# A change to a kernel

A Trainium2 kernel in raw Bass. Each change is traced through the code before it is run; then its result is given, and at the end why.

## The inputs

From the reference program:

~~~python
kernel_name = 'mk_macaron_d1_jaxref_r8_15e8fd'
_drawn_inputs = setup_inputs
def setup_inputs(seed: int=0):
    np.random.seed(seed)
    _w = jnp.asarray
    def _L0_attn_setup():
        import jax, jax.numpy as jnp
        import numpy as np
        D_MODEL = 128
        N_HEADS = 16
        WINDOW = 32
        SEQ = 512
        BATCH = 1
        NEG_INF = -1e+30
        key = jax.random.key(seed)
        ks = jax.random.split(key, 5)
        scale = 0.02
        inp = {'x': jax.random.normal(ks[0], (BATCH, SEQ, D_MODEL), jnp.float32)}
        for i, name in enumerate(['Wq', 'Wk', 'Wv', 'Wo']):
            inp[name] = jax.random.normal(ks[1 + i], (D_MODEL, D_MODEL), jnp.float32) * scale
        for name in ['bq', 'bk', 'bv', 'bo']:
            inp[name] = jnp.zeros((D_MODEL,), jnp.float32)
        return inp
    _L0_attn_in = _L0_attn_setup()
    def _L0_ffn_setup():
        import jax, jax.numpy as jnp
        import numpy as np
        D_MODEL = 128
        D_FF = 512
        NUM_EXPERTS = 8
        key = jax.random.key(seed)
        ks = jax.random.split(key, 8)
        scale_in = 1.0 / np.sqrt(D_MODEL)
        scale_ff = 1.0 / np.sqrt(D_FF)
        x = jax.random.normal(ks[0], (4, 256, D_MODEL), dtype=jnp.float32)
        gate_w = jax.random.uniform(ks[1], (NUM_EXPERTS, D_MODEL), jnp.float32, -scale_in, scale_in)
        gate_b = jax.random.uniform(ks[2], (NUM_EXPERTS,), jnp.float32, -scale_in, scale_in)
        expert_bias = jnp.zeros((NUM_EXPERTS,), dtype=jnp.float32)
        w1 = jax.random.uniform(ks[3], (NUM_EXPERTS, D_MODEL, D_FF), jnp.float32, -scale_in, scale_in)
        b1 = jax.random.uniform(ks[4], (NUM_EXPERTS, D_FF), jnp.float32, -scale_in, scale_in)
        w2 = jax.random.uniform(ks[5], (NUM_EXPERTS, D_FF, D_MODEL), jnp.float32, -scale_ff, scale_ff)
        b2 = jax.random.uniform(ks[6], (NUM_EXPERTS, D_MODEL), jnp.float32, -scale_ff, scale_ff)
        return {'x': x, 'gate_w': gate_w, 'gate_b': gate_b, 'expert_bias': expert_bias, 'w1': w1, 'b1': b1, 'w2': w2, 'b2': b2}
    _L0_ffn_in = _L0_ffn_setup()
    _d = {'L0_attn_x': _L0_attn_in['x'], 'L0_attn_Wq': _L0_attn_in['Wq'], 'L0_attn_bq': _L0_attn_in['bq'], 'L0_attn_Wk': _L0_attn_in['Wk'], 'L0_attn_bk': _L0_attn_in['bk'], 'L0_attn_Wv': _L0_attn_in['Wv'], 'L0_attn_bv': _L0_attn_in['bv'], 'L0_attn_Wo': _L0_attn_in['Wo'], 'L0_attn_bo': _L0_attn_in['bo'], 'L0_ffn_gate_w': _L0_ffn_in['gate_w'], 'L0_ffn_gate_b': _L0_ffn_in['gate_b'], 'L0_ffn_expert_bias': _L0_ffn_in['expert_bias'], 'L0_ffn_w1': _L0_ffn_in['w1'], 'L0_ffn_b1': _L0_ffn_in['b1'], 'L0_ffn_w2': _L0_ffn_in['w2'], 'L0_ffn_b2': _L0_ffn_in['b2']}
    _x0 = _d['L0_attn_x']
    _d['L0_attn_x'] = jax.random.normal(jax.random.fold_in(jax.random.key(seed), 1), (16, 256, 128), dtype=_x0.dtype)
    del _x0
    return _d
def setup_inputs(seed=0):
    import zlib
    import numpy as np
    out = dict(_drawn_inputs(seed))
    spreads = {'L0_attn_bq': (0.0, 0.8),
     'L0_attn_bk': (0.0, 0.8),
     'L0_attn_bv': (0.0, 0.301),
     'L0_attn_bo': (0.0, 0.1),
     'L0_ffn_expert_bias': (0.0, 0.1)}
    factors = {'L0_attn_Wq': 8.0, 'L0_attn_Wk': 8.0, 'L0_attn_Wv': 3.79}
    for name, (base, spread) in spreads.items():
        noise = np.random.default_rng([zlib.crc32(name.encode()), seed]).standard_normal(out[name].shape)
        drawn = base * np.exp(spread * noise) if base else spread * noise
        out[name] = jnp.asarray(drawn.astype(out[name].dtype))
    for name, factor in factors.items():
        out[name] = (out[name] * factor).astype(out[name].dtype)
    return out
~~~

## The kernel

This version passes the check below. Parts that the changes do not touch are left out, as marked.

~~~python
from contextlib import ExitStack
import numpy as np
import concourse.bass as bass
from concourse import mybir
F32 = mybir.dt.float32
BF16 = mybir.dt.bfloat16
I32 = mybir.dt.int32
ALU = mybir.AluOpType
ACT = mybir.ActivationFunctionType
AX = mybir.AxisListType
P = 128
BATCH, SEQ, D = 16, 256, 128
HEADS, HD, WINDOW = 16, 8, 32
EXPERTS, DFF = 8, 512
# ... lines 15 to 17 left out
TILES = TOKENS // P
HALF_TILES = TILES // 2
HALF_TOKENS = TOKENS // 2
GROUP = 4
GATES0 = TILES // GROUP
def gates(I):
    return (I + 1) * GATES0 // 2 if I < 2 else GATES0 + (I - 1) * BATCH // 2
FTILES = (HALF_TOKENS + EXPERTS * (P - 1)) // P
FLOOPS, FREST = divmod(FTILES, 4)
assert FREST == 3
EBITS = 3
EDIGITS = 24 // EBITS
EWORDS = -(-FTILES // EDIGITS)
FC = DFF // P
QB = 32
# ... lines 33 to 45 stand in the diff
def constants():
    c = np.zeros((P, N_CONSTS), np.float32)
    def put(name, a):
        at, n = CONSTS[name]
        c[:, at:at + n] = np.broadcast_to(a, (P, n))
    p = np.arange(P)
    q, k = (p % QB)[:, None], np.arange(2 * QB)[None, :]
    allowed = np.where(k < QB, k > q, k - QB <= q)
    block = np.where(allowed, 0.0, NEG)
    no_previous = np.where(allowed & (k >= QB), 0.0, NEG)
    put("ident", np.eye(P))
# ... lines 57 to 63 stand in the diff
    put("tile_steps", (P * np.arange(HALF_TILES))[None, :])
    put("earlier_expert", (e[None, :] < e[:, None]).reshape(1, -1))
    put("tile_number", np.arange(EWORDS * EDIGITS)[None, :])
# ... lines 67 to 72 left out
def wait(eng, sem, value):
    if isinstance(value, int) and value <= 0:
        return
    eng.wait_ge(sem, value)
# ... lines 77 to 90 left out
        top = self.words[1:]
# ... lines 92 to 105 left out
        self.eng, self.sem, self.base, self.k = eng, sem, 0, 0
    def then(self, ins):
        self.k += 1
        ins.then_inc(self.sem, 1)
        self.eng.wait_ge(self.sem, self.base + self.k)
# ... lines 111 to 115 left out
def macaron(nc, x, Wq, bq, Wk, bk, Wv, bv, Wo, bo, gate_w, gate_b, expert_bias, w1, b1, w2, b2, consts, ids, out):
    with ExitStack() as ctx:
        def sb(name, shape, dt=F32):
            return ctx.enter_context(nc.sbuf_tensor(name, shape, dt))
        def sem(name):
            return ctx.enter_context(nc.semaphore(name))
        X = sb("X", [P, TILES, D])
        XN = sb("XN", [P, TILES, D])
# ... lines 124 to 128 left out
        WQ, WK, WV, WO = (sb(n, [P, D]) for n in ("WQ", "WK", "WV", "WO"))
        BQKV = sb("BQKV", [P, 3])
# ... lines 131 to 133 left out
        C = sb("C", [P, N_CONSTS])
        def const(name):
# ... lines 136 to 144 stand in the diff
        GN = sb("GN", [P, 2, GROUP, D])
        GT = sb("GT", [P, 2, GROUP * D])
        L = sb("L", [P, TILES, EXPERTS])
        L0 = sb("L0", [P, GROUP, EXPERTS])
# ... lines 149 to 176 left out
        ys = sb("ys", [P, 4, D])
        IDS = sb("IDS", [P, (HALF_TILES + FTILES) * ID_RUN], I32)
        token_of = sb("token_of", [P, FTILES, ID_RUN], I32)
        zeros = sb("zeros", [P, D])
# ... lines 181 to 198 stand in the diff
        ids_d = nc.dram_tensor("sorted_ids", [FTILES * P, ID_RUN], I32, kind="Internal").ap()
        y_d = nc.dram_tensor("y_by_token", [HALF_TOKENS + FTILES * P, D], F32, kind="Internal").ap()
        x_loaded = [sem(f"x_loaded{g}") for g in range(4)]
        w_gate = sem("w_gate_loaded")
        w_attention = sem("w_attention_loaded")
# ... lines 204 to 208 left out
        const_ready = sem("const_ready")
        bufs_zeroed = sem("bufs_zeroed")
        dve_step = sem("dve_step")
        norm_waits = sem("norm_waits")
# ... lines 213 to 216 left out
        x_mid = sem("x_after_ffn")
# ... lines 218 to 220 left out
        gn_ready = sem("gn_ready")
        gx_full = sem("gx_full")
        gt_ready = sem("gt_ready")
        gl_full = sem("gl_full")
        gl_done = sem("gl_done")
# ... lines 226 to 248 left out
        an_ready = sem("an_ready")
        at_full = sem("at_full")
        at_ready = sem("at_ready")
        qk_full = sem("qk_full")
        qk_ready = sem("qk_ready")
# ... lines 254 to 263 stand in the diff
        o_read = sem("o_read")
        N_GATE, N_ATTENTION = 5, 7
# ... lines 266 to 273 left out
        def store_out(eng, q):
            eng.wait_ge(dve_phase, 5 + q)
            o_t = out.rearrange("b s d -> (b s) d").rearrange("(t p) d -> p t d", p=P)
            eng.dma_start(o_t[:, 4 * q:4 * q + 4, :], X[:, 4 * q:4 * q + 4, :]).then_inc(out_stored, 16)
        @block.sync
        def _(sp):
# ... lines 280 to 303 left out
            def store(I, j, s):
                if I == 3:
                    return
                sp.wait_ge(y_ready, done(I * FTILES + j))
                sp.dma_start(ys_d[I % 2][bass.ds(j * P, P), :], ys[:, s, :]).then_inc(y_stored[s], 16)
            def begin_ffn(I):
                if I == 2:
                    for q in range(4):
                        sp.wait_ge(gathered[0][q], 64)
                if I == 3:
                    for s in range(4):
                        sp.wait_ge(y_scattered[s], ID_SCATTERS)
                    sp.dma_start(token_of[:], ids_d.rearrange("(j p) w -> p j w", p=P)).then_inc(token_of_loaded, 16)
                sp.wait_ge(scattered[I], 16 * HALF_TILES)
# ... lines 318 to 323 stand in the diff
                    for s in range(4):
                        load(I, i * 4 + 4 + s, s)
                        store(I, i * 4 + s, s)
                for j in range(FTILES - FREST - 4, FTILES):
                    if j + 4 < FTILES:
                        load(I, j + 4, j % 4)
                    if j == FTILES - 2 and I in (0, 2):
# ... lines 331 to 336 stand in the diff
            for s in range(4):
                sp.wait_ge(y_scattered[s], ID_SCATTERS + transfers(1, s, 4, 0))
            for q in range(4):
                rows = slice(q * 4 * P, (q + 1) * 4 * P)
                sp.dma_start(YG[:, HALF_TILES + 4 * q:HALF_TILES + 4 * q + 4, :],
                             y_d[rows, :].rearrange("(t p) d -> p t d", p=P)).then_inc(y_back[q], 16)
            sp.wait_ge(out_stored, 16 * 8)
        @block.gpsimd
# ... lines 345 to 360 stand in the diff
                        out=xs_d[I % 2], out_offset=bass.IndirectOffsetOnAxis(ap=slot[I][:, t:t + 1], axis=0),
                        in_=XN[:, (I % 2) * HALF_TILES + t, :], in_offset=None).then_inc(scattered[I], 16)
# ... lines 363 to 370 left out
            def rsqrt(first, n, norm):
                tiles = slice(first, first + n)
                pool.wait_ge(mv_ready, norm + 1)
                chain.then(pool.tensor_tensor(var_eps[:, tiles], mv[:, tiles, 1], eps[:, tiles], ALU.add))
                return pool.tensor_tensor(rstd[:, tiles], var_eps[:, tiles], minus_half[:, tiles], ALU.pow)
            def normalised(dst, b, k):
                pool.sem_inc(pool_waits, 1)
                chain.then(pool.tensor_tensor(dst, x_of(b), mv[:, k:k + 2, 0:1].broadcast_to([P, 2, D]), ALU.subtract))
                return pool.tensor_tensor(dst, dst, rstd[:, k:k + 2].unsqueeze(2).broadcast_to([P, 2, D]), ALU.mult)
            def x_of(b):
# ... lines 381 to 400 stand in the diff
                                       ALU.add).then_inc(bo_added, 1)
            for h in range(2):
# ... lines 403 to 410 stand in the diff
                        for q in range(4):
                            pool.wait_ge(gathered[I][q], 64)
                if b == FIRST_STEP:
# ... lines 414 to 436 left out
        def _(act):
# ... lines 438 to 444 left out
            def gate_turned(G, s, tile, n, bank):
                act.wait_ge(gn_ready, G + 1)
                nc.scalar.copy(XN[:, bass.ds(tile, n), :], GN[:, s, 0:n, :])
                act.wait_ge(gx_full, G + 1)
                act.wait_ge(gl_full, AHEAD + G - 1)
                nc.scalar.copy(GT[:, s, 0:n * D], PS[:, bank, 0:n * D]).then_inc(gt_ready, 1)
            def ffn(I):
# ... lines 452 to 488 left out
                relu(j + 2, 0, e.next(2))
                act.sem_inc(act_phase, 1)
# ... lines 491 to 539 stand in the diff
                gate_turned(G, G % 2, G * GROUP, GROUP, GATE_X_B[G % 2])
            act.wait_ge(w_ffn, 64)
            nc.scalar.mul(B2[:], B2[:], 0.5).then_inc(b2_halved, 1)
            act.sem_inc(act_phase, 1)
# ... lines 544 to 549 stand in the diff
            ffn(3)
# ... lines 551 to 553 left out
        def _(dve):
            chain = Chain(dve, dve_step)
            e = Experts(dve, "dve")
            for c in (w1_ready, hb_ready, y_ready, gl_done):
                dve.sem_inc(c, AHEAD)
            for s in range(4):
                dve.sem_inc(y_stored[s], 16)
            def prepare_constants():
                def repeated(name, n):
                    return const(name).unsqueeze(1).broadcast_to([P, n, 2 * QB])
# ... lines 564 to 574 stand in the diff
                dve.sem_inc(norm_waits, 1)
                for t in range(k, k + n):
                    last = nc.vector.bn_aggr(mv[:, t, :], stats[:, t, :])
                return last
            def tile_statistics(tile, k):
                return nc.vector.bn_stats(stats[:, k, :], X[:, bass.ds(tile, 1), :].rearrange("p o d -> p (o d)"))
            def half_statistics(h):
                for t in range(HALF_TILES):
                    tile = h * HALF_TILES + t
                    if tile % (TILES // 4) == 0:
                        dve.wait_ge(x_loaded[tile // (TILES // 4)], 16)
                        dve.sem_inc(norm_waits, 1)
                    last = nc.vector.bn_stats(stats[:, tile, :], X[:, tile, :])
                chain.then(last)
                statistics(h * HALF_TILES, HALF_TILES).then_inc(mv_ready, 1)
            def gate_norm(G):
                dve.wait_ge(gt_ready, AHEAD + G - 1)
                for t in range(GROUP):
                    tile = G * GROUP + t
# ... lines 594 to 603 stand in the diff
                                        ALU.add).then_inc(gl_done, 1)
            def route(I, meanwhile=lambda: None):
                shape = [P, HALF_TILES, EXPERTS]
                logits = L[:, (I % 2) * HALF_TILES:(I % 2 + 1) * HALF_TILES, :]
                dve.wait_ge(gl_done, AHEAD + gates(I))
# ... lines 609 to 635 left out
                    r_ge[:], const("tile_number").unsqueeze(2).broadcast_to([P, EWORDS * EDIGITS, EXPERTS]),
# ... lines 637 to 688 left out
                add_b2(j + 2, 2, FLOOPS, e.next(2))
# ... lines 690 to 753 stand in the diff
            def ffn_ahead(I):
                def ahead():
                    dve.sem_inc(dve_phase, 1)
                    begin_ffn(I)
                return ahead
            for h in range(2):
                dve.wait_ge(rstd_ready, h + 1)
                first, end = h * GATES0 // 2, (h + 1) * GATES0 // 2
                gate_norm(first)
                gate_norm(first + 1)
                for G in range(first, end):
                    if G + 2 < end:
                        gate_norm(G + 2)
                    dve.wait_ge(gl_done, AHEAD + G)
# ... lines 768 to 786 left out
            def first_half():
                for q in range(4):
                    dve.wait_ge(gathered[2][q], 64)
                    add_ffn(4 * q, 4).then_inc(dve_phase, 1)
            ffn(3, first_half)
            for q in range(4):
                dve.wait_ge(y_back[q], 16)
                add_ffn(HALF_TILES + 4 * q, 4).then_inc(dve_phase, 1)
        @block.tensor
        def _(pe):
            for c in (xt_full, ha_full, hb_full, y_full, gl_full):
# ... lines 798 to 812 stand in the diff
                pe.wait_ge(oh_ready, I + 1)
                pe.wait_ge(gl_done, AHEAD + gates(I))
# ... lines 815 to 818 left out
                for k in range(HALF_TILES):
                    last = mm(PS[:, BANK_DVE, P:P + EXPERTS], ones_b[:], oh[:, k * EXPERTS:(k + 1) * EXPERTS],
                              start=False, stop=(k == HALF_TILES - 1))
                last.then_inc(rank_full, 1)
            def ffn(I):
# ... lines 824 to 836 left out
                def down(j, s):
# ... lines 838 to 841 left out
                    for c in range(FC):
                        last = mm(PS[:, Y_B[s], 0:D], hT[:, s, c, :], w2s[:, s, c, :],
# ... lines 844 to 860 left out
                down(j + 2, 0)
# ... lines 862 to 952 stand in the diff
                first, end = h * GATES0 // 2, (h + 1) * GATES0 // 2
                for G in range(first, end + 1):
                    if G < end:
                        pe.wait_ge(gt_ready, AHEAD + G - 1)
                        gate_turn(G, G % 2, GROUP, GATE_X_B[G % 2])
                    if G > first:
                        pe.wait_ge(gl_done, AHEAD + G - 2)
# ... lines 960 to 969 left out
            def after_loop():
# ... lines 971 to 976 stand in the diff
            pe.wait_ge(act_phase, 4)
# ... lines 978 to 985 stand in the diff
def attention_schedule(eng, step, chain=None, steps=0, before=lambda b: None, after_loop=lambda: None,
                       after=lambda b: None, first=FIRST_STEP):
# ... lines 988 to 995 left out
    with eng.Fori(0, count) as i:
        if chain:
            chain.enter(i, 2 * steps)
        for s in range(2):
            step(i * 2 + (LOOP[0] + s), s, lambda k: True)
        if chain:
            chain.leave(count)
# ... lines 1003 to 1009 stand in the diff
        "L0_ffn_b1", "L0_ffn_w2", "L0_ffn_b2"]
# ... lines 1011 to 1028 left out
~~~

## The check

Each version is built for the chip and then run in the instruction-level simulator with its race detector on. The run must end, and the outputs must be finite and agree with the reference within bounds. A version can fail by a data race, a semaphore race, a deadlock, NaN or inf, wrong values, a read of memory that it has not written, or a refusal by the build. The simulator fills memory that was never written with NaN and refuses most reads of bytes that still belong to an earlier tile. The race detector takes semaphore waits and drains, with what follows from them, as order. Queue order serves between TensorE's matmuls and transposes, except in the row-tile case below; on another engine it does not order a compute instruction's write after an earlier compute instruction's read, whatever the distance. It also counts as data races, when nothing orders them, two engines on one PSUM bank and 32-partition quadrant, reads included; two matmuls from different row tiles of one tiling mode into one bank and quadrant; and two Pool instructions in which different Q7 cores both read or both write the same 16 partitions, the cores being counted from each operand's start partition. A wait on an engine's compute instruction covers its earlier compute instructions. Most reads of SBUF or PSUM bytes last written under another tensor's name are refused, padding included.

## Change 1, to the kernel above

~~~diff
--- before.py
+++ after.py
@@ -33,13 +33,15 @@
 NQB = SEQ // QB
 G4 = HEADS // 4
 KPAD = QB + SEQ
+VW = QB + 4
 SCALE = float(HD) ** -0.5
 AHEAD = 4
 CONSTS = {}
 _at = 0
-for _name, _n in (("ident", P), ("mask", 2 * QB), ("mask_first", 2 * QB), ("head_col", 4), ("head_row_bd", P),
+for _name, _n in (("ident", P), ("mask", 2 * QB), ("mask_first", 2 * QB), ("head_col", 4),
                   ("before", P), ("rank_down", EXPERTS), ("tile_steps", HALF_TILES),
-                  ("earlier_expert", EXPERTS * EXPERTS), ("tile_number", EWORDS * EDIGITS), ("digit", EDIGITS)):
+                  ("earlier_expert", EXPERTS * EXPERTS), ("tile_number", EWORDS * EDIGITS), ("digit", EDIGITS),
+                  ("repeated", P), ("previous", QB), ("quarter_col", 4)):
     CONSTS[_name] = (_at, _n)
     _at += _n
 N_CONSTS = _at
@@ -57,7 +59,9 @@
     put("mask", block)
     put("mask_first", no_previous)
     put("head_col", (p[:, None] // HD) % 4 == np.arange(4)[None, :])
-    put("head_row_bd", (p[None, :] // HD) % 4 == p[:, None] // QB)
+    put("repeated", p[None, :] % QB == (p % QB)[:, None])
+    put("previous", (p % QB)[:, None] > np.arange(QB)[None, :])
+    put("quarter_col", (p // QB)[:, None] == np.arange(4)[None, :])
     put("before", p[:, None] < p[None, :])
     e = np.arange(EXPERTS)
     put("rank_down", (EXPERTS - e)[None, :])
@@ -136,9 +140,8 @@
             at, n = CONSTS[name]
             return C[:, at:at + n]
         ident = const("ident")
-        ident_b = sb("ident_b", [P, P], BF16)
-        mask_b = sb("mask_b", [P, 512], BF16)
-        mask_first_b = sb("mask_first_b", [P, 512], BF16)
+        repeated_b = sb("repeated_b", [P, P], BF16)
+        mask_b = sb("mask_b", [P, NQB * 2 * QB], BF16)
         before_b = sb("before_b", [P, P], BF16)
         ones_b = sb("ones_b", [P, P], BF16)
         BQM = sb("BQM", [P, 4])
@@ -181,18 +184,21 @@
         AN = sb("AN", [P, 2, 2, D])
         AT = sb("AT", [P, 2, SEQ])
         QH = sb("QH", [P, 2, 4, SEQ])
-        KG = sb("KG", [P, 2, G4, KPAD])
-        VB = sb("VB", [P, 2, NQB, P])
-        top = sb("top", [P, 2, 16])
-        E = sb("E", [P, 2, 16 * 2 * QB])
-        PT = sb("PT", [P, 2, (NQB + 1) * 256])
-        rden = sb("rden", [P, SEQ])
-        ON = sb("ON", [P, SEQ])
+        KS = sb("KS", [P, 2, KPAD])
+        WVX = sb("WVX", [P, 4, 3, QB])
+        VB = sb("VB", [P, 2, NQB * 2 * G4, VW])
+        top = sb("top", [P, G4 * NQB])
+        E = sb("E", [P, 2, G4 * NQB, QB])
+        PT = sb("PT", [P, 2, G4 * NQB, QB])
+        PU = sb("PU", [P, 2, G4 * NQB, QB])
+        rden = sb("rden", [P, 2 * G4, 4])
+        ON = sb("ON", [P, 2, D])
         OT = sb("OT", [P, SEQ])
         PS = ctx.enter_context(nc.psum_tensor("PS", [P, 8, 512], F32))
         BANK_ACT, BANK_DVE = 6, 7
         GATE_X_B, GATE_L_B = (BANK_ACT, 0), (BANK_DVE, 1)
-        ND = (4, 5)
+        TURN_B, QK_B, V_B, O_B = 4, 5, 6, 7
+        LOGITS_AT = 2 * G4 * VW
         XT_B, HA_B, HB_B, Y_B = (0, 1), (2, 3), (4, 5), (6, 7)
         xs_d = [nc.dram_tensor(f"sorted_x{h}", [FTILES * P, D], F32, kind="Internal").ap() for h in range(2)]
         ys_d = [nc.dram_tensor(f"sorted_y{h}", [FTILES * P, D], F32, kind="Internal").ap() for h in range(2)]
@@ -254,10 +260,16 @@
         v_full = sem("v_full")
         v_ready = sem("v_ready")
         s_full = sem("scores_full")
+        s_half = sem("scores_of_previous_copied")
+        s_read = sem("scores_packed")
         s_ready = sem("scores_ready")
         e_ready = sem("exp_ready")
         pt_ready = sem("probs_turned")
+        pu_ready = sem("probs_of_previous")
         pv_full = sem("pv_full")
+        ot_full = sem("ot_full")
+        xn_copied = sem("xn_copied")
+        weights_turned = sem("value_weights_ready")
         on_ready = sem("normalised_ready")
         ot_ready = sem("ot_ready")
         o_full = sem("o_full")
@@ -318,6 +330,11 @@
                 sp.wait_ge(xt_full, done(I * FTILES - 1))
                 for s in range(4):
                     load(I, s, s)
+            def keep_normed():
+                with sp.Fori(0, BATCH // 2) as i:
+                    for s in range(2):
+                        sp.wait_ge(gn_ready, i * 2 + (GATES0 + s + 1))
+                        sp.dma_start(XN[:, bass.ds(i * 4 + 2 * s, 2), :], GN[:, s, 0:2]).then_inc(xn_copied, 16)
             begin_ffn(0)
             for I in range(4):
                 with sp.Fori(0, FLOOPS - 1) as i:
@@ -331,6 +348,7 @@
                         begin_ffn(I + 1)
                     store(I, j, j % 4)
                 if I == 1:
+                    keep_normed()
                     begin_ffn(2)
             for q in range(4):
                 store_out(sp, q)
@@ -345,16 +363,20 @@
         def _(pool):
             pool.memset(zeros[:], 0.0).then_inc(zeros_ready, 1)
             chain = Chain(pool, pool_step)
+            pool.sem_inc(xn_copied, 16 * AHEAD)
             pool.memset(ones_b[:], 1.0)
             pool.memset(eps[:], EPS)
             chain.then(pool.memset(minus_half[:], -0.5))
             pool.memset(VB[:], 0.0)
-            pool.memset(KG[:], 0.0).then_inc(bufs_zeroed, 1)
+            pool.memset(KS[:], 0.0).then_inc(bufs_zeroed, 1)
             def spread(k, n):
                 return range(HALF_TILES * k // n, HALF_TILES * (k + 1) // n)
             def scatter(I, tiles):
                 pool.wait_ge(slots_ready, I + 1)
-                pool.wait_ge(gt_ready, AHEAD + gates(I))
+                if I < 2:
+                    pool.wait_ge(gt_ready, AHEAD + gates(I))
+                else:
+                    pool.wait_ge(xn_copied, 16 * (AHEAD + gates(I) - GATES0))
                 pool.wait_ge(pads_zeroed[I % 2], 16)
                 for t in tiles:
                     pool.indirect_dma_start(
@@ -381,20 +403,27 @@
                 return X[:, bass.ds(b * 2, 2), :]
             def add_ffn(b):
                 pool.tensor_tensor(x_of(b), x_of(b), YG[:, bass.ds(b * 2, 2), :], ALU.add).then_inc(x_mid, 1)
+            def mask_previous(b, s):
+                pool.wait_ge(pt_ready, b + 1)
+                wait(pool, pv_full, b - 1)
+                pool.tensor_tensor(PU[:, s], PT[:, s], const("previous").unsqueeze(1).broadcast_to([P, G4 * NQB, QB]),
+                                   ALU.mult).then_inc(pu_ready, 1)
             def step(b, s, have):
-                if have(3) and not (isinstance(b, int) and b < 0):
-                    add_ffn(b + 3)
-                if not have(3) and not have(-1):
+                if have(-1):
+                    mask_previous(b - 1, 1 - s)
+                if have(4) and not (isinstance(b, int) and b < 0):
+                    add_ffn(b + 4)
+                if not have(3) and not have(-3):
                     return
-                chain.then(rsqrt(4 * s, 4, b + (2 - FIRST_STEP)))
-                if have(-1):
-                    pool.wait_ge(gt_ready, AHEAD + GATES0 + b - 2)
+                o = 1 - s
+                chain.then(rsqrt(4 * o, 4, b + (1 - FIRST_STEP)))
+                if have(-3):
+                    wait(pool, gx_full, GATES0 + b - 4 if have(-5) else 0)
+                    wait(pool, xn_copied, b * 16 if have(-5) else 0)
+                    normalised(GN[:, o, 0:2], b - 3, 4 * o + 2).then_inc(gn_ready, 1)
                 if have(3):
                     wait(pool, at_full, b + 2)
-                if have(-1):
-                    normalised(GN[:, 1 - s, 0:2], b - 1, 4 * s + 2).then_inc(gn_ready, 1)
-                if have(3):
-                    normalised(AN[:, 1 - s], b + 3, 4 * s).then_inc(an_ready, 1)
+                    normalised(AN[:, o], b + 3, 4 * o).then_inc(an_ready, 1)
                     pool.wait_ge(an_ready, b + 4)
                     pool.sem_inc(pool_waits, 1)
                     pool.tensor_tensor(x_of(b + 3), x_of(b + 3), BO[:].unsqueeze(1).broadcast_to([P, 2, D]),
@@ -403,8 +432,16 @@
                 rsqrt(h * HALF_TILES, HALF_TILES, h).then_inc(rstd_ready, 1)
             for I in range(2):
                 scatter(I, range(HALF_TILES))
+            pool.wait_ge(w_attention, 16 * N_ATTENTION)
+            pool.wait_ge(const_ready, 1)
+            wv = WV[:].rearrange("p (g r j) -> p r g j", r=4, j=HD)
+            for t, sign in enumerate((-1.0, 1.0, 1.0)):
+                for r in range(4):
+                    pool.tensor_scalar(WVX[:, r, t, :].rearrange("p (g j) -> p g j", j=HD), wv[:, r], sign, None, ALU.mult)
+            chain.then(pool.tensor_copy(VB[:, :, :, QB:VW].rearrange("p s m h -> p (s m) h"),
+                                        const("quarter_col").unsqueeze(1).broadcast_to([P, 2 * NQB * 2 * G4, 4])))
+            pool.sem_inc(weights_turned, 1)
             gather(0, range(HALF_TILES))
-            pool.wait_ge(w_attention, 16 * N_ATTENTION)
             def before(b):
                 for first, I in ((FIRST_STEP, 0), (LOOP[0], 1)):
                     if b == first:
@@ -491,49 +528,57 @@
             def at_copy(b, s):
                 act.wait_ge(at_full, b + 1)
                 wait(act, v_full, b - 1)
-                nc.scalar.copy(AT[:, s, :], PS[:, BANK_ACT, 0:SEQ]).then_inc(at_ready, 1)
+                nc.scalar.copy(AT[:, s, :], PS[:, TURN_B, 0:SEQ]).then_inc(at_ready, 1)
             def qk_copy(b, s):
                 act.wait_ge(qk_full, b + 1)
-                wait(act, s_full, 2 * b - 2)
+                wait(act, s_full, b - 1)
                 for h in range(4):
-                    nc.scalar.activation(QH[:, s, h, :], PS[:, BANK_ACT, 0:SEQ], ACT.Identity,
+                    nc.scalar.activation(QH[:, s, h, :], PS[:, QK_B, 0:SEQ], ACT.Identity,
                                          bias=BQM[:, h:h + 1], scale=const("head_col")[:, h:h + 1])
-                for g in range(G4):
-                    r = slice(32 * g, 32 * g + 32)
-                    last = nc.scalar.activation(KG[r, s, g, QB:KPAD], PS[r, BANK_ACT, SEQ:2 * SEQ], ACT.Identity,
-                                                bias=BQKV[r, 1:2])
-                last.then_inc(qk_ready, 1)
-            def exp(b, u):
-                act.wait_ge(s_ready, 2 * b + u + 1)
-                nc.scalar.activation(E[:, u, :], E[:, u, :], ACT.Exp, scale=SCALE).then_inc(e_ready, 1)
+                nc.scalar.activation(KS[:, s, QB:KPAD], PS[:, QK_B, SEQ:2 * SEQ], ACT.Identity,
+                                     bias=BQKV[:, 1:2]).then_inc(qk_ready, 1)
+            def copy_previous(b, s):
+                act.wait_ge(s_full, b + 1)
+                wait(act, pt_ready, b - 1)
+                nc.scalar.copy(E[:, s], PS[:, 0:G4, :].rearrange("p g (m w k) -> p (g m) w k", w=2, k=QB)[:, :, 0, :]
+                               ).then_inc(s_half, 1)
+            def exp(b, s):
+                act.wait_ge(s_ready, b + 1)
+                e2 = E[:, s].rearrange("p m k -> p (m k)")
+                nc.scalar.activation(e2, e2, ACT.Exp, scale=SCALE).then_inc(e_ready, 1)
+            def gate_copy(b, s, beside):
+                act.wait_ge(gx_full, GATES0 + b + 1)
+                if beside:
+                    act.wait_ge(ot_full, b + 3)
+                act.wait_ge(gl_full, AHEAD + GATES0 + b - 1)
+                nc.scalar.copy(GT[:, s, 0:2 * D], PS[:, TURN_B, SEQ:2 * SEQ]).then_inc(gt_ready, 1)
             def ot_bias(b):
-                act.wait_ge(on_ready, b + 1)
+                act.wait_ge(ot_full, b + 1)
                 wait(act, o_full, b)
-                nc.scalar.activation(OT[:], ON[:], ACT.Identity, bias=BQKV[:, 2:3]).then_inc(ot_ready, 1)
+                nc.scalar.activation(OT[:], PS[:, TURN_B, 0:SEQ], ACT.Identity, bias=BQKV[:, 2:3]).then_inc(ot_ready, 1)
             def values(b, s):
                 act.wait_ge(v_full, b + 1)
                 wait(act, pv_full, b - 1)
                 for r in range(4):
                     rows = slice(32 * r, 32 * r + 32)
-                    last = nc.scalar.copy(
-                        VB[rows, s].rearrange("p k (g r j) -> p (k g) r j", r=4, j=HD)[:, :, r, :],
-                        PS[rows, BANK_ACT, 2 * D:].rearrange("p (m j) -> p m j", j=HD))
+                    last = nc.scalar.copy(VB[rows, s, :, r * HD:(r + 1) * HD],
+                                          PS[rows, V_B, :].rearrange("p (m j) -> p m j", j=HD))
                 last.then_inc(v_ready, 1)
             def step(b, s, have):
                 if have(0):
-                    exp(b, 0)
-                if have(-2):
-                    gate_turned(GATES0 + b - 2, s, (b - 2) * 2, 2, BANK_ACT)
-                if have(1):
-                    values(b + 1, 1 - s)
-                if have(0):
-                    exp(b, 1)
+                    values(b, s)
                 if have(2):
                     at_copy(b + 2, s)
+                if have(1):
+                    copy_previous(b + 1, 1 - s)
+                if have(0):
+                    exp(b, s)
+                if have(2):
+                    qk_copy(b + 2, s)
+                if have(-3):
+                    gate_copy(b - 3, 1 - s, have(-1))
                 if have(-1):
                     ot_bias(b - 1)
-                if have(2):
-                    qk_copy(b + 2, s)
             act.wait_ge(const_ready, 1)
             act.wait_ge(bufs_zeroed, 1)
             for G in range(GATES0):
@@ -544,6 +589,7 @@
             ffn(0)
             ffn(1)
             act.wait_ge(w_attention, 16 * N_ATTENTION)
+            act.wait_ge(weights_turned, 1)
             attention_schedule(act, step)
             act.sem_inc(act_phase, 1)
             ffn(2)
@@ -564,11 +610,10 @@
                 def blocks(mask, at, n):
                     return mask[:, at * 2 * QB:(at + n) * 2 * QB].rearrange("p (m k) -> p m k", k=2 * QB)
                 dve.wait_ge(w_gate, 16 * N_GATE)
-                nc.vector.tensor_copy(ident_b[:], ident)
+                nc.vector.tensor_copy(repeated_b[:], const("repeated"))
                 nc.vector.tensor_copy(before_b[:], const("before"))
-                nc.vector.tensor_copy(blocks(mask_b, 0, 8), repeated("mask", 8))
-                nc.vector.tensor_copy(blocks(mask_first_b, 0, 4), repeated("mask_first", 4))
-                nc.vector.tensor_copy(blocks(mask_first_b, 4, 4), repeated("mask", 4))
+                nc.vector.tensor_copy(blocks(mask_b, 0, 1), repeated("mask_first", 1))
+                nc.vector.tensor_copy(blocks(mask_b, 1, NQB - 1), repeated("mask", NQB - 1))
                 nc.vector.tensor_scalar(BQM[:], const("head_col"), BQKV[:, 0:1], None,
                                         ALU.mult).then_inc(const_ready, 1)
             def statistics(k, n):
@@ -594,10 +639,10 @@
                     last = nc.vector.tensor_scalar(GN[:, G % 2, t, :], X[:, tile, :], mv[:, tile, 0:1],
                                                    rstd[:, tile:tile + 1], ALU.subtract, ALU.mult)
                 last.then_inc(gn_ready, 1)
-            def gate_logits(G, tile, n, bank):
+            def gate_logits(G, tile, n, bank, at=2 * D):
                 dve.wait_ge(gl_full, AHEAD + G + 1)
                 chain.then(nc.vector.tensor_tensor(
-                    L0[:, 0:n], PS[:, bank, 2 * D:2 * D + n * EXPERTS].rearrange("p (t e) -> p t e", t=n),
+                    L0[:, 0:n], PS[:, bank, at:at + n * EXPERTS].rearrange("p (t e) -> p t e", t=n),
                     GB[:, 0, :].unsqueeze(1).broadcast_to([P, n, EXPERTS]), ALU.add))
                 nc.vector.tensor_tensor(L[:, bass.ds(tile, n), :], L0[:, 0:n],
                                         GB[:, 1, :].unsqueeze(1).broadcast_to([P, n, EXPERTS]),
@@ -690,64 +735,67 @@
             def add_ffn(tile, n):
                 xt = X[:, tile:tile + n, :]
                 return nc.vector.tensor_tensor(xt, xt, YG[:, tile:tile + n, :], ALU.add)
-            def softmax(b, u):
-                sc = PS[:, 2 * u:2 * u + 2, :].rearrange("p k (m n) -> p (k m) n", n=2 * QB)
-                dve.wait_ge(s_full, 2 * b + u + 1)
-                chain.then(nc.vector.tensor_reduce(top[:, u, :], sc, AX.X, ALU.max))
-                nc.vector.tensor_tensor(E[:, u, :].rearrange("p (m n) -> p m n", n=2 * QB), sc,
-                                        top[:, u, :].unsqueeze(2).broadcast_to([P, 16, 2 * QB]),
+            def pack(b, s):
+                sc = PS[:, 0:G4, :].rearrange("p g (m w k) -> p (g m) w k", w=2, k=QB)
+                dve.wait_ge(s_half, b + 1)
+                nc.vector.tensor_tensor(E[:, s], E[:, s], sc[:, :, 1, :], ALU.max).then_inc(s_read, 1)
+            def subtract_max(b, s):
+                dve.wait_ge(s_read, b + 1)
+                dve.sem_inc(norm_waits, 1)
+                chain.then(nc.vector.tensor_reduce(top[:], E[:, s], AX.X, ALU.max))
+                nc.vector.tensor_tensor(E[:, s], E[:, s], top[:].unsqueeze(2).broadcast_to([P, G4 * NQB, QB]),
                                         ALU.subtract).then_inc(s_ready, 1)
-            def turn(b, s, u):
-                dve.wait_ge(e_ready, 2 * b + u + 1)
+            def turn(b, s):
+                dve.wait_ge(e_ready, b + 1)
                 wait(dve, pv_full, b - 1)
-                at = 4 * u * 256 + QB
-                dst = PT[:, s, :]
-                dst = bass.AP(dst.tensor, dst.offset + at, [dst.ap[0], [2 * QB, 16], [256 - QB, 2], [1, QB]])
-                nc.vector.transpose(dst, E[:, u, :].rearrange("p (m k n) -> p m k n", k=2, n=QB)).then_inc(pt_ready, 1)
-            def normalise(b, s):
+                nc.vector.transpose(PT[:, s], E[:, s]).then_inc(pt_ready, 1)
+            def normalise(b):
+                sums = PS[:, O_B, 0:2 * G4 * VW].rearrange("p (m w) -> p m w", w=VW)
                 dve.wait_ge(pv_full, b + 1)
-                chain.then(nc.vector.reciprocal(rden[:], PS[:, ND[s], SEQ:2 * SEQ]))
-                wait(dve, ot_ready, b)
-                nc.vector.tensor_tensor(ON[:], PS[:, ND[s], 0:SEQ], rden[:], ALU.mult).then_inc(on_ready, 1)
+                chain.then(nc.vector.reciprocal(rden[:], sums[:, :, QB:VW]))
+                wait(dve, ot_full, b)
+                nc.vector.tensor_tensor(ON[:].rearrange("p u (g h j) -> p (u g) h j", g=G4, j=HD),
+                                        sums[:, :, 0:QB].rearrange("p m (h j) -> p m h j", j=HD),
+                                        rden[:].unsqueeze(3).broadcast_to([P, 2 * G4, 4, HD]),
+                                        ALU.mult).then_inc(on_ready, 1)
             def residual(b):
                 dve.wait_ge(o_full, b + 1)
                 dve.wait_ge(bo_added, b + 1)
                 xt = X[:, bass.ds(b * 2, 2), :]
-                nc.vector.tensor_tensor(xt, xt, PS[:, BANK_DVE, 0:2 * D].rearrange("p (t n) -> p t n", t=2),
+                nc.vector.tensor_tensor(xt, xt, PS[:, O_B, 0:2 * D].rearrange("p (t n) -> p t n", t=2),
                                         ALU.add).then_inc(o_read, 1)
             def step(b, s, have):
                 if have(0):
-                    softmax(b, 0)
-                    softmax(b, 1)
-                if have(-1):
-                    normalise(b - 1, 1 - s)
+                    pack(b, s)
+                if have(-4):
+                    dve.wait_ge(gl_full, AHEAD + GATES0 + b - 3)
+                if have(-2):
+                    residual(b - 2)
+                if have(-4):
+                    gate_logits(GATES0 + b - 4, (b - 4) * 2, 2, O_B, LOGITS_AT)
                 if have(0):
-                    turn(b, s, 0)
-                if have(3):
-                    dve.wait_ge(x_mid, b + 4)
+                    subtract_max(b, s)
+                if have(4):
+                    dve.wait_ge(x_mid, b + 5)
                     dve.sem_inc(norm_waits, 1)
                     for t in range(2):
-                        last = tile_statistics((b + 3) * 2 + t, 4 * s + t)
-                if have(0):
-                    turn(b, s, 1)
+                        last = tile_statistics((b + 4) * 2 + t, 4 * s + t)
                 if have(-2):
-                    dve.wait_ge(gl_full, AHEAD + GATES0 + b - 1)
-                if have(-1):
-                    residual(b - 1)
-                if have(-2):
-                    gate_logits(GATES0 + b - 2, (b - 2) * 2, 2, BANK_DVE)
-                if have(-1):
-                    dve.wait_ge(o_read, b)
+                    dve.wait_ge(o_read, b - 1)
                     dve.sem_inc(norm_waits, 1)
                     for t in range(2):
-                        last = tile_statistics((b - 1) * 2 + t, 4 * s + 2 + t)
-                if have(3) or have(-1):
+                        last = tile_statistics((b - 2) * 2 + t, 4 * s + 2 + t)
+                if have(4) or have(-2):
                     chain.then(last)
-                    wait(dve, an_ready, min(b + 2, BATCH) if isinstance(b, int) else b + 2)
-                    if have(-3):
-                        dve.wait_ge(gn_ready, GATES0 + b - 2)
-                    first, end = 0 if have(3) else 2, 4 if have(-1) else 2
+                    wait(dve, an_ready, min(b + 3, BATCH) if isinstance(b, int) else b + 3)
+                    if have(-4):
+                        dve.wait_ge(gn_ready, GATES0 + b - 3)
+                    first, end = 0 if have(4) else 2, 4 if have(-2) else 2
                     statistics(4 * s + first, end - first).then_inc(mv_ready, 1)
+                if have(-1):
+                    normalise(b - 1)
+                if have(0):
+                    turn(b, s)
             half_statistics(0)
             half_statistics(1)
             prepare_constants()
@@ -798,15 +846,15 @@
                 pe.sem_inc(c, AHEAD)
             def mm(*a, **k):
                 return nc.tensor.matmul(*a, skip_group_check=True, **k)
-            def gate_turn(G, s, n, bank):
+            def gate_turn(G, s, n, bank, at=0):
                 pe.wait_ge(gn_ready, G + 1)
                 for t in range(n):
-                    last = nc.tensor.transpose(PS[:, bank, t * P:(t + 1) * P], GN[:, s, t, :], ident)
+                    last = nc.tensor.transpose(PS[:, bank, at + t * P:at + (t + 1) * P], GN[:, s, t, :], ident)
                 last.then_inc(gx_full, 1)
-            def gate_mm(G, s, n, bank):
+            def gate_mm(G, s, n, bank, at=2 * D):
                 pe.wait_ge(gt_ready, AHEAD + G + 1)
                 for t in range(n):
-                    last = mm(PS[:, bank, 2 * D + t * EXPERTS:2 * D + (t + 1) * EXPERTS], GT[:, s, t * P:(t + 1) * P],
+                    last = mm(PS[:, bank, at + t * EXPERTS:at + (t + 1) * EXPERTS], GT[:, s, t * P:(t + 1) * P],
                               GW[:], start=True, stop=True)
                 last.then_inc(gl_full, 1)
             def route(I):
@@ -862,91 +910,103 @@
             def turn_a(b, s):
                 pe.wait_ge(an_ready, b + 1)
                 for t in range(2):
-                    last = nc.tensor.transpose(PS[:, BANK_ACT, t * P:(t + 1) * P], AN[:, s, t, :], ident)
+                    last = nc.tensor.transpose(PS[:, TURN_B, t * P:(t + 1) * P], AN[:, s, t, :], ident)
                 last.then_inc(at_full, 1)
             def project_qk(b, s):
                 pe.wait_ge(at_ready, b + 1)
-                mm(PS[:, BANK_ACT, 0:SEQ], WQ[:], AT[:, s, :], start=True, stop=True)
-                mm(PS[:, BANK_ACT, SEQ:2 * SEQ], WK[:], AT[:, s, :], start=True, stop=True).then_inc(qk_full, 1)
+                mm(PS[:, QK_B, 0:SEQ], WQ[:], AT[:, s, :], start=True, stop=True)
+                mm(PS[:, QK_B, SEQ:2 * SEQ], WK[:], AT[:, s, :], start=True, stop=True).then_inc(qk_full, 1)
             def project_v(b, s):
-                pe.wait_ge(at_ready, b + 1)
                 for k in range(NQB):
+                    n = 3 if k + 1 < NQB else 2
                     for r in range(4):
-                        last = mm(PS[32 * r:32 * r + 32, BANK_ACT, 2 * D + k * 32:2 * D + (k + 1) * 32],
-                                  AT[:, s, k * QB:(k + 1) * QB],
-                                  WV[:].rearrange("p (g r j) -> p g r j", r=4, j=HD)[:, :, r, :],
-                                  start=True, stop=True)
+                        last = mm(PS[32 * r:32 * r + 32, V_B, 2 * k * QB:(2 * k + n) * QB],
+                                  AT[:, s, k * QB:(k + 1) * QB], WVX[:, r, 0:n, :].rearrange("p t c -> p (t c)"),
+                                  start=(k == 0), stop=True)
                 last.then_inc(v_full, 1)
-            def scores(b, s, u):
+            def scores(b, s):
                 pe.wait_ge(qk_ready, b + 1)
-                wait(pe, s_ready, 2 * b + u - 1)
-                for k in range(2):
-                    mask = mask_first_b if u == 0 and k == 0 else mask_b
-                    mm(PS[:, 2 * u + k, :], ident_b[:], mask[:], start=True, stop=False)
-                    for c in range(2):
-                        q = QB * (4 * u + 2 * k + c)
-                        for h in range(4):
-                            last = mm(PS[32 * h:32 * h + 32, 2 * u + k, 256 * c:256 * c + 256],
-                                      QH[:, s, h, q:q + QB], KG[:, s, :, q:q + 2 * QB], start=False, stop=True)
+                wait(pe, s_read, b)
+                for g in range(G4):
+                    r = slice(32 * g, 32 * g + 32)
+                    mm(PS[:, g, :], repeated_b[r, :], mask_b[r, :], start=True, stop=False)
+                for k in range(NQB):
+                    for g in range(G4):
+                        r = slice(32 * g, 32 * g + 32)
+                        last = mm(PS[:, g, 2 * k * QB:2 * (k + 1) * QB], QH[r, s, :, k * QB:(k + 1) * QB],
+                                  KS[r, s, k * QB:(k + 2) * QB], start=False, stop=True)
                 last.then_inc(s_full, 1)
-            def weigh(b, s, u):
-                pe.wait_ge(pt_ready, 2 * b + u + 1)
+            def weigh(b, s):
+                pe.wait_ge(pt_ready, b + 1)
+                pe.wait_ge(pu_ready, b + 1)
                 pe.wait_ge(v_ready, b + 1)
-                if u == 0:
-                    wait(pe, on_ready, b - 1)
-                for kb in (range(3) if u == 0 else range(3, NQB)):
-                    n = min(2 * QB, SEQ - kb * QB)
+                for u in range(2):
                     for g in range(G4):
-                        rhs = PT[:, s, (kb + 1) * 256 + g * 64:(kb + 1) * 256 + g * 64 + n]
-                        r = slice(32 * g, 32 * g + 32)
-                        mm(PS[r, ND[s], kb * QB:kb * QB + n], VB[:, s, kb, r], rhs, start=(kb == 0), stop=False)
-                        last = mm(PS[r, ND[s], SEQ + kb * QB:SEQ + kb * QB + n], bd_ones(g), rhs, start=False,
-                                  stop=True)
-                if u == 1:
-                    last.then_inc(pv_full, 1)
-            def bd_ones(g):
-                return const("head_row_bd")[:, 32 * g:32 * g + 32]
+                        at = (u * G4 + g) * VW
+                        for c in range(4):
+                            k = 4 * u + c
+                            last = mm(PS[32 * c:32 * c + 32, O_B, at:at + VW], PT[:, s, g * NQB + k, :],
+                                      VB[:, s, (2 * k + 1) * G4 + g, :], start=True, stop=(k == 0))
+                        for c in range(4):
+                            k = 4 * u + c
+                            if k:
+                                last = mm(PS[32 * c:32 * c + 32, O_B, at:at + QB], PU[:, s, g * NQB + k, :],
+                                          VB[:, s, 2 * k * G4 + g, 0:QB], start=False, stop=True)
+                last.then_inc(pv_full, 1)
+            def turn_o(b):
+                pe.wait_ge(on_ready, b + 1)
+                for t in range(2):
+                    last = nc.tensor.transpose(PS[:, TURN_B, t * P:(t + 1) * P], ON[:, t, :], ident)
+                last.then_inc(ot_full, 1)
             def project_o(b):
                 pe.wait_ge(ot_ready, b + 1)
                 for t in range(2):
-                    last = mm(PS[:, BANK_DVE, t * D:(t + 1) * D], OT[:, t * P:(t + 1) * P], WO[:],
+                    last = mm(PS[:, O_B, t * D:(t + 1) * D], OT[:, t * P:(t + 1) * P], WO[:],
                               start=True, stop=True)
                 last.then_inc(o_full, 1)
             def step(b, s, have):
-                if have(-1):
-                    weigh(b - 1, 1 - s, 1)
-                if have(1) or have(-2):
-                    wait(pe, qk_ready, b + 2 if have(1) else BATCH)
-                first = isinstance(b, int) and b < 0
-                if first and have(1):
-                    scores(b + 1, 1 - s, 0)
-                if have(1):
-                    project_v(b + 1, 1 - s)
+                if have(-3) and (have(-2) or have(-4)):
+                    pe.wait_ge(o_read, b - 2)
+                if have(-5) and (have(-2) or have(-4)):
+                    pe.wait_ge(gl_done, AHEAD + GATES0 + b - 4)
                 if have(-2):
-                    wait(pe, gt_ready, AHEAD + GATES0 + b - 2)
-                    gate_turn(GATES0 + b - 2, s, 2, BANK_ACT)
-                if have(1) and not first:
-                    scores(b + 1, 1 - s, 0)
+                    pe.wait_ge(on_ready, b - 1)
+                    project_o(b - 2)
+                if have(-4):
+                    gate_mm(GATES0 + b - 4, s, 2, O_B, LOGITS_AT)
                 if have(2):
-                    if have(-2):
-                        pe.wait_ge(gt_ready, AHEAD + GATES0 + b - 1)
-                    if have(1):
-                        pe.wait_ge(v_ready, b + 2)
+                    wait(pe, ot_ready, b - 1 if have(-2) else 0)
                     turn_a(b + 2, s)
                 if have(1):
-                    scores(b + 1, 1 - s, 1)
+                    scores(b + 1, 1 - s)
+                if have(2):
+                    wait(pe, qk_ready, b + 2 if have(1) else 0)
+                    project_qk(b + 2, s)
                 if have(-1):
-                    wait(pe, o_read, b - 1)
-                    wait(pe, gl_done, AHEAD + GATES0 + b - 2)
-                    project_o(b - 1)
-                if have(-2):
-                    if not have(-1):
-                        pe.wait_ge(gl_done, AHEAD + GATES0 + b - 2)
-                    gate_mm(GATES0 + b - 2, s, 2, BANK_DVE)
-                if have(2):
-                    project_qk(b + 2, s)
-                if have(0):
-                    weigh(b, s, 0)
+                    if have(-2):
+                        pe.wait_ge(o_read, b - 1)
+                    if have(-4):
+                        pe.wait_ge(gl_done, AHEAD + GATES0 + b - 3)
+                    wait(pe, on_ready, b - 1 if have(-2) else 0)
+                    weigh(b - 1, 1 - s)
+                if have(1):
+                    pe.wait_ge(at_ready, b + 2)
+                    wait(pe, v_ready, b + 1 if have(0) else 0)
+                    project_v(b + 1, 1 - s)
+                if have(-3):
+                    if have(2):
+                        pe.wait_ge(at_ready, b + 3)
+                    elif have(-2):
+                        pe.wait_ge(ot_ready, b - 1)
+                    else:
+                        pe.wait_ge(gt_ready, AHEAD + GATES0 + b - 3)
+                    gate_turn(GATES0 + b - 3, 1 - s, 2, TURN_B, SEQ)
+                if have(-1):
+                    if have(2):
+                        pe.wait_ge(at_ready, b + 3)
+                    elif have(-2):
+                        pe.wait_ge(ot_ready, b - 1)
+                    turn_o(b - 1)
             pe.wait_ge(w_gate, 16 * N_GATE)
             pe.wait_ge(const_ready, 1)
             for h in range(2):
@@ -971,6 +1031,7 @@
                 route(2)
                 pe.wait_ge(dve_phase, 3)
             pe.wait_ge(w_attention, 16 * N_ATTENTION)
+            pe.wait_ge(weights_turned, 1)
             attention_schedule(pe, step, after_loop=after_loop)
             pe.wait_ge(gl_done, AHEAD + GATES0 + BATCH)
             route(3)
@@ -978,8 +1039,8 @@
             pe.wait_ge(dve_phase, 4)
             ffn(2)
             ffn(3)
-FIRST_STEP, LAST_STEP = -3, BATCH + 2
-LOOP = (2, BATCH - 4)
+FIRST_STEP, LAST_STEP = -4, BATCH + 4
+LOOP = (4, BATCH - 4)
 FFN_STEPS = -1
 def straight_step(step, b):
     step(b, b % 2, lambda k: 0 <= b + k < BATCH)
@@ -1003,7 +1064,7 @@
     after_loop()
     for b in range(LOOP[1], LAST_STEP):
         straight(b)
-STEPS_OF_DVE = 5
+STEPS_OF_DVE = 4
 STEPS_OF_POOL = 4
 _INS = ["L0_attn_x", "L0_attn_Wq", "L0_attn_bq", "L0_attn_Wk", "L0_attn_bk", "L0_attn_Wv", "L0_attn_bv",
         "L0_attn_Wo", "L0_attn_bo", "L0_ffn_gate_w", "L0_ffn_gate_b", "L0_ffn_expert_bias", "L0_ffn_w1",
~~~

### Trace

1. Hunks in order.
 - Constants: `head_row_bd` goes; `repeated`, `previous`, `quarter_col` come. `mask_first_b` merges into `mask_b`.
 - Buffers: `KG`→`KS`; `VB`, `E`, `PT` are reshaped; `PU`, `WVX` are new. Banks: scores 0-3, `TURN_B` 4, `QK_B` 5, `V_B` 6, `O_B` 7, logits at column 288.
 - Semaphores: `s_half`, `s_read`, `pu_ready`, `ot_full`, `xn_copied`, `weights_turned`.
 - SP: `keep_normed` copies GN to XN by DMA (ACT did it in the steps). Pool: `xn_copied` waits, `mask_previous`, WVX/VB setup.
 - ACT, DVE, PE steps are reordered; the schedule is -4..19 with loop 4..11; `STEPS_OF_DVE` is 4.

2. Score arithmetic. The mask matmul contracts 32 rows of `repeated_b[r, :]`, so row m gets mask row m%32. It writes all 512 columns of bank g with start=True; the eight score matmuls then add 64 columns each. Does any bank see two row tiles? Row tile g writes only bank g, so no. From block 1 on, previous keys are open for k>q, current ones for k<=q, so the max packs one open score per column.

3. Value arithmetic. Block k writes slots 2k, 2k+1, 2k+2 with -V, +V, +V. k=0 uses start=True in each quadrant (columns 0:96). k=1 writes 64:160: slot 2 adds (bits set), slots 3 and 4 overwrite (bits clear), as the Trainium skill's PSUM page describes. k=7 has n=2 and ends at 512. Slot 2k holds V(k-1)-V(k). PT times the current slot plus PU times the difference slot is the right sum; k=0 skips the latter.

4. `weigh`: each start=True clears bits of bank 7 in quadrant c. Its PU partner, start=False, follows before the next start=True in that quadrant; finished columns keep data. Sums reach column 288, logits 288:304. `quarter_col` supplies the four denominators, written by Pool under `VB` before `weights_turned`; ACT writes only columns 0:32. Closed.

5. Bank 7 across engines, step b. `project_o(b-2)` waits `on_ready` b-1, `o_read` b-2 and `gl_done` for gate b-5. DVE waits `gl_full` for gate b-4 before `residual(b-2)`, hence after both PE writes. `weigh(b-1)` then waits `o_read` b-1 and `gl_done` through gate b-4. At b=18, have(-2) is false but `o_read` 16 is still waited on. Ordered.

6. Bank 4. `turn_a(b+2)` waits `ot_ready` b-1, and the preceding `gate_mm(b-4)` has waited for that gate copy. `gate_turn` waits `at_ready` b+3. `gate_copy(b-3)` waits both `gx_full` and `ot_full` b, so `turn_o(b-1)` cannot write beside it. At b=16 `turn_o` waits `ot_ready` 15. Ordered. Banks 0-3: `scores(b+1)` waits `s_read` b+1, and `pack` waits `s_half`.

7. Deadlock question for a middle step, b=6. PE `scores(7)` needs `pack(6)`, first in DVE step 6, which needs ACT `copy_previous(6)` of step 5. `weigh(5)` needs `pu_ready` 6, first in Pool step 6, which needs `turn(5)` of DVE step 5. ACT `exp(6)` needs `subtract_max(6)`, behind `residual(4)` and gate 2, both early on PE. `normalise(5)` follows `weigh(5)`. No cycle appears.

8. Statistics counts: DVE step b brings `mv_ready` to b+7; Pool waits norm+1 = b+6, so it uses step b-1's data in slots 4*o. Slot reuse waits `an_ready` b+3 and `gn_ready` GATES0+b-3, both Pool step b-1. DVE chain steps: subtract_max, gate_logits, statistics, normalise = 4. Pool: rsqrt 2, normalised 2 = 4. The code that sets `x_mid` for b<0 is left out.

9. SBUF: VB grows 10,240 bytes, PT shrinks 10,240, PU adds 8,192, KG→KS saves 6,912, WVX adds 1,536, the mask saves 1,024. Net growth is about 1 KiB; the total cannot be formed. `pack` and `normalise` each read one PSUM tensor, which is legal.

10. `xn_copied` starts at 64 through `pool.sem_inc(xn_copied, 16 * AHEAD)`. Pool step b writes GN slot (b-3)%2, last holding batch b-5. Its wait is `b * 16`: 64 plus 16 for each of copies 0..b-5. In total the count is right.

11. Can another increment meet that wait? SP issues copy b-4 once `gn_ready` reaches its value, which Pool produced in step b-1. Pool step b-1 waited only for copy b-6. At b=6, copy 2 may be issued when Pool waits for 96, meant for copies 0 and 1. SP waits only on `gn_ready` between DMAs, never on `xn_copied`, so copies 1 and 2 can be in flight on one semaphore. If some of copy 2's increments land before the last of copy 1's, 64+16+16 = 96 is met while copy 1 still reads GN slot 1, which Pool then overwrites.

12. Does the queue order them? Both are SP DMAs, but the Trainium skill's DMA page says completion is not FIFO per issuing engine, and that two in-flight DMAs sharing one semaphore let the later one's engine completions fill the count. Among compute instructions, the check credits queue order only to TensorE. Printed `y_stored[s]` uses one semaphore per slot; `gathered[I][q]` waits for its full 64. Neither pattern covers `xn_copied`.

13. `scatter` for I=2 has the same shape: it waits 16*(4+16-8) = 192, copies 0..7. Pool step 11 has already released batch 8, so copy 8 may fill a missing part of copy 7 while the indirect DMA reads XN. The other direction is safe: SP waited `scattered[1]` in full before overwriting XN.

14. Weighing: arithmetic, banks and the cycle test hold. The fault found is the shared `xn_copied`, whose partial waits can be met by increments of a later DMA. It arises on the first GN reuses in the loop, before scatter(2). It should be reported as a semaphore race, with a GN data race as its consequence. The remaining doubt is whether the detector orders DMAs of one queue.

Verdict before the run: it fails with a semaphore race (chance of passing: 30 in 100).

### Result

The version was refused by the build.

~~~text
AssertionError: matmul: the stationary operand (lhsT) lowers to [[2048, 32], [256, 4], [1, 32]], which must be a [K, M] pattern with exactly one free dimension (got 3 dims including the partition dim); slice or rearrange lhsT so its free dims merge (the compiler back end: "RHS AP can only have one free dimension")
  line 1046, in straight_step: step(b, b % 2, lambda k: 0 <= b + k < BATCH)
  line 981, in step: scores(b + 1, 1 - s)
  line 936, in scores: last = mm(PS[:, g, 2 * k * QB:2 * (k + 1) * QB], QH[r, s, :, k * QB:(k + 1) * QB],
  line 848, in mm: return nc.tensor.matmul(*a, skip_group_check=True, **k)
~~~

## Trying a fix

The build refuses the stationary operand of `scores`, `QH[r, s, :, k * QB:(k + 1) * QB]`. `QH` is `[P, 2, 4, SEQ]` with SEQ 256, so a partition holds 2048 elements and the heads stand 256 apart. Slicing 32 queries leaves `[256, 4], [1, 32]`, two free dimensions that cannot merge. The old code took one head index per matmul; the changed line takes all four. The repair places the four 32-query pieces of a block side by side, so `QH` becomes block-major and `qk_copy` writes that layout. This keeps one matmul per group and block, with row 32h+q. The other printed stationary operands are single runs. Step 11's fault in `xn_copied` is separate and is mended too: SP waits for every earlier copy before issuing the next.

~~~diff
--- before.py
+++ after.py
@@ -184,5 +184,5 @@
         AN = sb("AN", [P, 2, 2, D])
         AT = sb("AT", [P, 2, SEQ])
-        QH = sb("QH", [P, 2, 4, SEQ])
+        QH = sb("QH", [P, 2, NQB, 4, QB])
         KS = sb("KS", [P, 2, KPAD])
         WVX = sb("WVX", [P, 4, 3, QB])
@@ -335,4 +335,5 @@
                     for s in range(2):
                         sp.wait_ge(gn_ready, i * 2 + (GATES0 + s + 1))
+                        sp.wait_ge(xn_copied, i * 32 + 16 * (AHEAD + s))
                         sp.dma_start(XN[:, bass.ds(i * 4 + 2 * s, 2), :], GN[:, s, 0:2]).then_inc(xn_copied, 16)
             begin_ffn(0)
@@ -534,5 +535,6 @@
                 wait(act, s_full, b - 1)
                 for h in range(4):
-                    nc.scalar.activation(QH[:, s, h, :], PS[:, QK_B, 0:SEQ], ACT.Identity,
+                    nc.scalar.activation(QH[:, s, :, h, :],
+                                         PS[:, QK_B, 0:SEQ].rearrange("p (k q) -> p k q", q=QB), ACT.Identity,
                                          bias=BQM[:, h:h + 1], scale=const("head_col")[:, h:h + 1])
                 nc.scalar.activation(KS[:, s, QB:KPAD], PS[:, QK_B, SEQ:2 * SEQ], ACT.Identity,
@@ -934,5 +936,6 @@
                     for g in range(G4):
                         r = slice(32 * g, 32 * g + 32)
-                        last = mm(PS[:, g, 2 * k * QB:2 * (k + 1) * QB], QH[r, s, :, k * QB:(k + 1) * QB],
+                        last = mm(PS[:, g, 2 * k * QB:2 * (k + 1) * QB],
+                                  QH[r, s, k, :, :].rearrange("p h q -> p (h q)"),
                                   KS[r, s, k * QB:(k + 2) * QB], start=False, stop=True)
                 last.then_inc(s_full, 1)
~~~

Each stationary slice is now one run of 128 elements, and `QH` keeps its size. The SP wait asks for 64 plus 16 per earlier copy; the next copy's increments then follow all those that Pool's waits count, and no copy waits on itself. The refusal came early in the build of the TensorE steps, so the rest of them is untried: bank order, the accumulated value differences and the left-out start of `x_mid` could still fail. The traced orders look sound. Chance of passing: 64 in 100.

The patched version passed the check.

The pass confirms that the build accepts block-major `QH` and that the result agrees with the reference; the patched version was not run on a chip. The layout cures the refusal and keeps the four-head matmul. No run tested the `xn_copied` wait alone, so its need is unproven. That wait gives up the overlap of neighbouring copies; one semaphore per `GN` slot in `keep_normed` and Pool's waits would keep it.

## Why change 1 failed

The deciding rule comes from the build's message: a stationary operand has one free dimension beside its partitions. A slice that takes a run of queries from each of several heads meets it only when its free dims merge, as they do when those runs lie end to end.

Before the change, each matmul took a single head index, `QH[:, s, h, q:q + QB]`, so the head-major layout never mattered. The slice over several groups, `KG[:, s, :, q:q + 2 * QB]`, was the moving operand, which the build accepted in that form.

On a chip. The build refuses this version, so no program exists and nothing reaches a chip.

The trace in hindsight. Step 2 left out the deciding check. It opened `scores` with the words "Score arithmetic" and checked row tiles, columns and the mask, but never wrote the stationary operand as a pattern. Step 9 closed operand legality with "`pack` and `normalise` each read one PSUM tensor, which is legal", and looked at no matmul operand. The removed call, with its single-index stationary slice and its multi-dimension slice only on the moving side, hinted that the two roles differ.

Step 14 ranked the `xn_copied` race first. No run tested that race, since the failing version stopped in the build and the patched version already has the added wait. The arithmetic of steps 10, 11 and 13 recounts correctly, and the DMA page cited in step 12 supports it as a likely fault. In the patched version SP issues copy c only once `xn_copied` has reached 64 + 16c. The increments of a later copy then follow those that Pool's waits count.

To carry over. When a change gathers several heads into the stationary operand of one matmul, write out its [step, count] pairs from the buffer's shape and check that the free dims merge into one, before tracing any ordering.
